# Modulated linear attention block followed by a top-2 mixture of experts

A Trainium2 kernel in raw Bass, and a series of changes to it. Each change is traced through the code, then its result is given.

The first pass streams 32 token tiles through layer-norm statistics on the vector engine, normalisation on the scalar engine and per-batch Gram products on the tensor engine. Meanwhile `wg` chunks are loaded into the `stage_g` ring, and `split_high` and `split_low` turn them into `wg_hi` and `wg_lo`. The attention stage works on the Gram matrices and ends in `c_mat` and `c0_bc`, after which a second pass applies them per tile and forms the router scores. Routing tables and a loop over expert tiles follow. Each engine runs its own instruction stream, and semaphore counts such as `xhat_done`, `wg_in`, `wghi_done` and `wglo_done` order the engines and the buffer reuse.

## The inputs

The reference program's inputs, by name, type and shape:

~~~text
L0_attn_x: float32 [4, 1024, 256]
L0_attn_Wqkv_w: float32 [768, 256]
L0_attn_Wqkv_b: float32 [768]
L0_attn_gn_w: float32 [256]
L0_attn_gn_b: float32 [256]
L0_attn_out_w: float32 [256, 256]
L0_attn_out_b: float32 [256]
L0_ffn_W_A: float32 [8, 64, 256]
L0_ffn_W_B: float32 [8, 512, 64]
L0_ffn_W_up: float32 [8, 512, 256]
L0_ffn_W_down: float32 [8, 256, 512]
L0_c: float32 [4, 256]
L0_wmod: float32 [256, 1536]
~~~

## The kernel

This version passes the check below. Parts that the changes do not touch are left out, as marked.

~~~python
from contextlib import ExitStack
import concourse.bass as bass
from concourse import mybir
P = 128
ALU = mybir.AluOpType
ACT = mybir.ActivationFunctionType
F32 = mybir.dt.float32
F32R = mybir.dt.float32r
I32 = mybir.dt.int32
U32 = mybir.dt.uint32
AX_X = mybir.AxisListType.X
BATCH, SEQ, D = 4, 1024, 256
HEADS = 32
HEAD = D // HEADS
EXPERTS, TOPK, RANK, FF = 8, 2, 64, 512
EPS = 1e-5
GATE_MIN = 0.25
HC = D // P
FC = FF // P
TB = SEQ // P
TILES = BATCH * TB
TOKENS = BATCH * SEQ
ETILES = (TOPK * TOKENS + EXPERTS * (P - 1)) // P
XBUFS = 4
X1BUFS = 8
HALF = (FF + RANK) // 2
UA_W = EXPERTS * HC * 2 * HALF
B_W = EXPERTS * FF
G_W = UA_W + B_W
D_W = EXPERTS * FC * D
G_CHUNKS = TILES
G_CHUNK = G_W // G_CHUNKS
G_EVERY = 2
G_FIRST = TILES // G_EVERY
G_LATER = (G_CHUNKS - G_FIRST) // (2 * BATCH)
D_CHUNK = D_W // TILES
GBUFS = 4
MVBUFS = 4
E_LAG = 3
LOG_P = P.bit_length() - 1
OUT_LAG = E_LAG + 2
EARLY = TILES - TB
GROUP = 4
GROUPS = TOPK * TILES // GROUP
TABLE_BUFS = 4
ROWBUFS = 4
POOL_CONSTS = 8
ZEROS_SET = 4
STAT_MU, STAT_SQ, STAT_SCALE, STAT_SHIFT = 2, 8, 10, 12
ROUTE_CONSTS = 6
class Region:
    def __init__(self, nc, base, end):
        self.nc, self.at, self.end = nc, base, end
    def take(self, name, shape, dt=F32):
        size = 4
        for n in shape[1:]:
            size *= n
        t = self.nc.alloc_sbuf_tensor_at(name, shape, dt, offset=self.at)
        self.at += -(-size // 64) * 64
        assert self.at <= self.end, (name, self.at, self.end)
        return t
    def rewind(self, at):
        self.at = at
def build(nc, x, c_t, wmod, wqkv_t, wq, bq_cols, bkv_row, gn_cols, wo_t, out_b, wg, wd, out):
    h2_dram = nc.dram_tensor("h2_rows", [TOKENS, 2 * D], F32).ap()
    mod_dram = nc.dram_tensor("mod_rows", [BATCH, 4, D], F32).ap()
# ... lines 67 to 69 left out
    with ExitStack() as ctx:
        def sem(name):
            return ctx.enter_context(nc.semaphore(name))
        ps = ctx.enter_context(nc.psum_tensor("ps", [P, 8, 512], F32))
# ... lines 74 to 293 left out
        def gram_copies(b):
            g = ps[:, 2 * b:2 * b + 2, :]
            return ((g12[:, b, :], g[:, 0, P:D]), (xs_raw[:, b, 0:1], g[:, 0, D:D + 1]),
                    (xs_raw[:, b, 1:2], g[:, 1, P:P + 1]))
        def gram_scalings(b):
            g = ps[:, 2 * b:2 * b + 2, :]
            return ((gram[:, b, 0, :], g[:, 0, 0:D + 1], sc_cols[:, HC, b:b + 1]),
                    (gram[:, b, 1, P:D + 1], g[:, 1, 0:P + 1], sc_cols[:, HC + 1, b:b + 1]))
        def token_steps(eng, step, lag, alone=1, between={}):
            for t in range(alone * TB):
                step(t // TB, t % TB, lambda n, t=t: t >= n)
                if t in between:
                    between[t]()
            with eng.Fori(alone, BATCH) as b:
                for k in range(TB):
                    step(b, k, lambda n: True)
            for k in range(lag):
                step(BATCH, k, lambda n, k=k: n > k)
                if TILES + k in between:
                    between[TILES + k]()
        def chunk_of(b, k):
            return b * (TB // G_EVERY) + k // G_EVERY, k // G_EVERY % GBUFS
        def up_banks(par):
            return ps[:, 5 * par:5 * par + 2, :]
        def back(b, k, n):
            return (b, k - n) if k >= n else (b - 1, k - n + TB)
        def table_steps(eng, step):
            for g in range(TABLE_BUFS):
                step(g, g, True, False)
            with eng.Fori(1, GROUPS // TABLE_BUFS - 1) as m:
                for g in range(TABLE_BUFS):
                    step(m * TABLE_BUFS + g, g, False, False)
            for g in range(TABLE_BUFS):
                step(GROUPS - TABLE_BUFS + g, g, False, g == TABLE_BUFS - 1)
        UNROLL = 2 * ROWBUFS
        PEEL = ETILES % UNROLL
        assert PEEL > OUT_LAG
        def expert_steps(eng, step, lag, enter=lambda s, n: None):
            enter(0, PEEL)
            for s in range(PEEL):
                step(s, s % ROWBUFS, lambda n, s=s: s >= n, lambda n, bufs, s=s: (s - n) // bufs)
            with eng.Fori(0, (ETILES - PEEL) // UNROLL) as m:
                enter(m * UNROLL + PEEL, UNROLL)
                for j in range(UNROLL):
                    step(m * UNROLL + (PEEL + j), (PEEL + j) % ROWBUFS, lambda n: True,
                         lambda n, bufs, j=j: m * (UNROLL // bufs) + (PEEL + j - n) // bufs)
            enter(ETILES, lag)
            for s in range(ETILES, ETILES + lag):
                step(s, s % ROWBUFS, lambda n, s=s: s - n < ETILES, lambda n, bufs, s=s: (s - n) // bufs)
        block = ctx.enter_context(nc.Block())
        @block.sync
        def _(sp):
            def first_pass(b, k, have):
                t = b * TB + k
                if have(X1BUFS):
                    sp.wait_ge(xhat_done, t - X1BUFS + 1)
                sp.dma_start(x1_bufs[k % X1BUFS], x_v[:, bass.ds(b, 1), k, :]).then_inc(x1_in[k % X1BUFS], 16)
                if k % G_EVERY == 0:
                    n, buf = chunk_of(b, k)
                    if have(GBUFS * G_EVERY):
                        sp.wait_ge(wglo_done, n - GBUFS + 1)
                    sp.dma_start(stage_g[:, buf, :], wg[:, bass.ds(n * G_CHUNK, G_CHUNK)]).then_inc(wg_in[buf], 16)
            def modulation_weights(part):
                w = slice(0, 2 * D) if part == 0 else slice(2 * D, 6 * D)
                sp.dma_start(wmod_sb[:, :, w], wmod[:, :, w]).then_inc(wmod_in, 16)
            def load(dst, src, done):
                return lambda: sp.dma_start(dst[:], src).then_inc(done, 16)
            token_steps(sp, first_pass, 0, 2, {
                3: lambda: modulation_weights(0), 5: load(wqkv_sb, wqkv_t, qkv_in),
# ... lines 363 to 365 left out
            for n in range(G_FIRST, G_CHUNKS):
                sp.wait_ge(wglo_done, n - GBUFS + 1)
                sp.dma_start(stage_g[:, n % GBUFS, :], wg[:, n * G_CHUNK:(n + 1) * G_CHUNK])\
                  .then_inc(wg_in[n % GBUFS], 16)
            sp.wait_ge(mod_out, 16)
            for b in range(BATCH):
# ... lines 372 to 374 left out
            sp.wait_ge(xhat_done, TILES)
            sp.wait_ge(wglo_done, G_CHUNKS)
            sp.dma_start(sb_bc[:], mod_dram[:, 1, :].partition_broadcast(P)).then_inc(sb_in, 16)
            def second_pass(b, k, have):
# ... lines 379 to 390 left out
                if have(0):
                    if have(2):
                        sp.wait_ge(d_wlo, t - 1)
                    sp.dma_start(stage_d[:, k % 2, :], wd[:, bass.ds(t * D_CHUNK, D_CHUNK)])\
                      .then_inc(wd_in[k % 2], 16)
            token_steps(sp, second_pass, 6)
            for i in range(2):
                sp.wait_ge(e_out[i], 16 * ((ETILES - i + 1) // 2))
# ... lines 399 to 404 left out
        def _(act):
# ... lines 406 to 409 left out
            def split_high(n, buf, uses):
                act.wait_ge(wg_in[buf], 16 * uses)
                act.activation(wg_hi[:, bass.ds(n * G_CHUNK, G_CHUNK)], stage_g[:, buf, :], ACT.Copy)\
                   .then_inc(wghi_done, 1)
            def first_pass(b, k, have):
                t = b * TB + k
                i, o = k % 2, 1 - k % 2
                if have(1):
                    act.wait_ge(mv_done, t)
                    act.activation(std[:, o:o + 1], mv[:, (k - 1) % MVBUFS, 1:2], ACT.Sqrt, bias=eps_col[:, 0:1])\
                       .then_inc(std_done, 1)
                if have(3):
                    act.wait_ge(nmr_done, t - 2)
                    if have(5):
                        act.wait_ge(gram_done, t - 4)
                    act.activation(xhat[:, o, 0:D], x1_bufs[(k - 3) % X1BUFS][:, 0, :], ACT.Identity,
                                   scale=rstd1[:, bass.ds(t - 3, 1)], bias=nmr1[:, bass.ds(t - 3, 1)])\
                       .then_inc(xhat_done, 1)
                if have(0) and k % G_EVERY == 0:
                    n, buf = chunk_of(b, k)
                    split_high(n, buf, b * (TB // G_EVERY // GBUFS) + k // G_EVERY // GBUFS + 1)
            token_steps(act, first_pass, 3, 2)
            act.wait_ge(mod_cols, 2)
            for b in range(0, BATCH, 2):
                act.wait_ge(gram_done, TB * (b + 1))
                for out_, in_ in gram_copies(b):
                    act.activation(out_, in_, ACT.Copy)
                for i, (out_, in_, scale) in enumerate(gram_scalings(b)):
                    ins = act.activation(out_, in_, ACT.Copy, scale=scale)
                ins.then_inc(att_ev["gram_a"], 1)
            for b in range(BATCH):
                act.wait_ge(att_pe["g21"], b + 1)
                act.activation(gram[:, b, 1, 0:P], bank[4 + b][:, 0:P], ACT.Copy, scale=sc_cols[:, HC + 1, b:b + 1])
                act.activation(xs_row[0:1, b, :], bank[4 + b][0:1, P:3 * P], ACT.Copy).then_inc(att_ev["g21"], 1)
            for b in range(BATCH):
                act.wait_ge(att_pe["p1"], b + 1)
                for i in range(HC):
                    ins = act.activation(p1[:, b, i, :], bank[b][:, i * D:(i + 1) * D], ACT.Copy,
                                         scale=sc_cols[:, HC + i, b:b + 1])
                ins.then_inc(att_ev["p1"], 1)
                for n in range(G_FIRST + G_LATER * b, G_FIRST + G_LATER * (b + 1)):
                    split_high(n, n % GBUFS, n // GBUFS + 1)
            act.wait_ge(mod_out, 16)
            act.wait_ge(bkv_in, 16 * BATCH)
            for b in range(BATCH):
                act.wait_ge(att_pe["acn"], b + 1)
                act.activation(a_cn[:, b, :, :], bank[b][:, :].rearrange("p (i d) -> p i d", i=HC), ACT.Copy)\
                   .then_inc(att_ev["acn"], 1)
            for n in range(G_FIRST + G_LATER * BATCH, G_CHUNKS):
                split_high(n, n % GBUFS, n // GBUFS + 1)
            for b in range(BATCH):
                act.wait_ge(att_pe["cols"], b + 1)
                act.activation(cols[:, b, :], bank[4 + b][:, 0:6], ACT.Copy).then_inc(att_ev["cols"], 1)
            act.wait_ge(stat_pe, 2)
            act.activation(stat[:, 5, :, :], bank[1][:, 0:BATCH * HC].rearrange("p (b j) -> p b j", b=BATCH),
                           ACT.Sqrt, bias=eps_col[:, 0:1]).then_inc(stat_std, 1)
            act.wait_ge(stat_step, STAT_SCALE)
            for b in range(BATCH):
                for j in range(HC):
                    ins = act.activation(a_cn[:, b, j, :], a_cn[:, b, j, :], ACT.Copy, scale=stat[:, 6, b, j:j + 1])
                ins.then_inc(att_ev["scaled"], 1)
            def second_pass(b, k, have):
                t = b * TB + k
                i, o = k % 2, 1 - k % 2
                if have(5):
                    act.wait_ge(d_th, t - 4)
                    if have(7):
                        act.wait_ge(d_gate, t - 6)
                    act.activation(hd_hi[:, o, :, :], bank[2][:, 0:D].rearrange("p (i q) -> p i q", i=HC), ACT.Copy)\
                       .then_inc(d_hi, 1)
# ... lines 480 to 485 left out
                if have(0):
                    act.wait_ge(x2_in[k % XBUFS], 16 * (TB // XBUFS * b + k // XBUFS + 1))
                    if have(2):
                        act.wait_ge(d_tx, t - 1)
                    act.activation(xhat[:, i, 0:D], xbuf[:, k % XBUFS, :], ACT.Identity, scale=rstd1[:, bass.ds(t, 1)],
                                   bias=nmr1[:, bass.ds(t, 1)]).then_inc(d_xhat, 1)
                if have(1):
                    act.wait_ge(d_tx, t)
# ... lines 494 to 503 left out
            def scores(first, last):
                act.wait_ge(d_sum, last)
                act.activation(ssum[:, first:last, :], ssum[:, first:last, :], ACT.Sqrt).then_inc(scores_done, 1)
            token_steps(act, second_pass, 6, 1, {TILES: lambda: scores(0, EARLY)})
            scores(EARLY, TILES)
            act.wait_ge(diff_done, 1)
            act.activation(weight[:, 1, :], weight[:, 0, :], ACT.Exp).then_inc(exp_done, 1)
            def table_values(g, buf, first, last):
                act.wait_ge(cols_done, g + 1)
                for j in range(GROUP):
                    ins = act.activation(col_values[:, buf, j, 0, :], in_col[:, buf, j, :], ACT.Copy,
                                         scale=values[:, bass.ds(g * GROUP + j, 1)])
                ins.then_inc(col_value_done, 1)
# ... lines 517 to 552 left out
        def _(pe):
            def transpose(out_, in_):
                return pe.transpose(out_, in_, ident[0:in_.shape[0], 0:in_.shape[0]])
            def modulation_columns():
                pe.wait_ge(cond_act, 1)
                pe.wait_ge(wmod_in, 16)
                for q in range(2 * HC):
                    for i in range(HC):
                        ins = pe.matmul(bank[6][:, q * BATCH:(q + 1) * BATCH], wmod_sb[:, i, q * P:(q + 1) * P],
                                        cs_sb[:, i, :], start=(i == 0), stop=(i == HC - 1))
                ins.then_inc(mod_prod, 1)
            def biases_q():
                pe.wait_ge(mod_cols, 1)
                pe.wait_ge(qkv_in, 3 * 16)
                for j in range(HC):
                    for i in range(HC):
                        ins = pe.matmul(bank[5][:, j * BATCH:(j + 1) * BATCH], wqkv_sb[:, i, j * P:(j + 1) * P],
                                        sc_cols[:, i, :], start=(i == 0), stop=(i == HC - 1))
                ins.then_inc(bias_prod, 1)
            def biases_kv(i):
                ins = pe.matmul(bank[7][0:BATCH, :], sc_cols[:, i, :], wqkv_sb[:, i, D:3 * D],
                                start=(i == 0), stop=(i == HC - 1))
                if i == HC - 1:
                    ins.then_inc(bias_prod, 1)
            def banks_free():
                pe.wait_ge(mod_cols, 2)
                pe.wait_ge(bias_set, 2)
            def first_pass(b, k, have):
                t = b * TB + k
                xb = xhat[:, k % 2, :]
                pe.wait_ge(xhat_done, t + 1)
                pe.matmul(ps[:, bass.ds(2 * b, 1), 0:D + 1], xb[:, 0:P], xb[:, 0:D + 1],
                          start=(k == 0), stop=(k == TB - 1))
                pe.matmul(ps[:, bass.ds(2 * b + 1, 1), 0:P + 1], xb[:, P:D], xb[:, P:D + 1],
                          start=(k == 0), stop=(k == TB - 1)).then_inc(gram_done, 1)
            token_steps(pe, first_pass, 0, 2, {4: modulation_columns, 8: biases_q, 9: lambda: biases_kv(0),
                                               11: lambda: biases_kv(1), 15: banks_free})
            pe.wait_ge(const_set, POOL_CONSTS)
            pe.wait_ge(att_ev["gram_a"], BATCH // 2)
            pe.wait_ge(att_ev["gram_v"], BATCH // 2)
            for b in range(BATCH):
                transpose(bank[4 + b][:, 0:P], g12[:, b, :])
                for i in range(HC):
                    ins = transpose(bank[4 + b][0:1, (i + 1) * P:(i + 2) * P], xs_raw[:, b, i:i + 1])
                ins.then_inc(att_pe["g21"], 1)
            pe.wait_ge(wmod_in, 32)
            for n in range(4):
                for i in range(HC):
                    ins = pe.matmul(bank[n][0:BATCH, 0:D], cs_sb[:, i, :], wmod_sb[:, i, (n + 2) * D:(n + 3) * D],
                                    start=(i == 0), stop=(i == HC - 1))
                ins.then_inc(mod_prod, 1)
            pe.wait_ge(bkv_in, 16 * BATCH)
            for b in range(BATCH):
                pe.wait_ge(mod_rows, b + 1)
                pe.wait_ge(att_ev["g21"], b + 1)
                for i in range(HC):
                    for m in range(HC):
                        pe.matmul(bank[b][:, i * D:(i + 1) * D], gram[:, b, m, i * P:(i + 1) * P],
# ... lines 611 to 660 left out
                ins.then_inc(att_pe["cols"], 1)
            for n, (row, step) in enumerate(((1, STAT_MU), (4, STAT_SQ))):
                pe.wait_ge(stat_step, step)
                pe.matmul(bank[n][:, 0:BATCH * HC], headavg[:], stat[:, row, :, :].rearrange("p b j -> p (b j)"),
                          start=True, stop=True).then_inc(stat_pe, 1)
            pe.wait_ge(stat_std, 1)
            pe.wait_ge(stat_step, STAT_SHIFT)
            for b in range(BATCH):
                pe.wait_ge(att_ev["scaled"], b + 1)
                for i in range(HC):
                    for j in range(HC):
                        ins = pe.matmul(bank[b][:, i * D:(i + 1) * D], a_cn[:, b, j, i * P:(i + 1) * P], wo_sb[:, j, :],
                                        start=(j == 0), stop=(j == HC - 1))
                ins.then_inc(att_pe["c"], 1)
                pe.wait_ge(att_ev["ones"], b + 1)
                for j in range(HC):
                    ins = pe.matmul(bank[4 + b][:, 0:D], p1[:, b, j, 0:P], wo_sb[:, j, :],
                                    start=(j == 0), stop=(j == HC - 1))
                ins.then_inc(att_pe["c0"], 1)
            pe.wait_ge(att_ev["c0"], BATCH)
            pe.wait_ge(att_ev["c"], BATCH)
            pe.wait_ge(wglo_done, G_CHUNKS)
            def three(out_, hi, lo, w_hi, w_lo, first, last):
                pe.matmul(out_, hi, w_hi, start=first, stop=False)
                pe.matmul(out_, hi, w_lo, start=False, stop=False)
                return pe.matmul(out_, lo, w_hi, start=False, stop=last)
            def second_pass(b, k, have):
                t = b * TB + k
                i, o = k % 2, 1 - k % 2
                if have(1):
                    pe.wait_ge(d_xhat, t)
                    if have(2):
                        pe.wait_ge(d_xt, t - 1)
                    transpose(bank[0][:, 0:P], xhat[:, o, 0:P])
                    transpose(bank[0][:, P:D], xhat[:, o, P:D]).then_inc(d_tx, 1)
                if have(2):
                    bo, _ = back(b, k, 2)
                    pe.wait_ge(d_xt, t - 1)
                    if have(3):
                        pe.wait_ge(d_x2, t - 2)
                    for m in range(HC):
                        ins = pe.matmul(bank[1][:, 0:D], xt[:, m, :], c_mat[:, bass.ds(bo, 1), m, :],
                                        start=(m == 0), stop=(m == HC - 1))
                    ins.then_inc(d_c, 1)
                def gates(m):
                    w_hi, w_lo = (w[:, 0:UA_W].rearrange("p (e m c k) -> p m e c k", e=EXPERTS, m=HC, c=2)
                                  [:, m, :, :, FF // 2:HALF] for w in (wg_hi, wg_lo))
                    return three(bank[3 + o][:, :].rearrange("p (e c r) -> p e c r", e=EXPERTS, c=2),
                                 hd_hi[:, o, m, :], hd_lo[:, o, m, :], w_hi, w_lo, m == 0, m == HC - 1)
# ... lines 710 to 720 left out
                if have(5):
                    gates(1).then_inc(d_gate, 1)
            token_steps(pe, second_pass, 5)
            pe.wait_ge(pick_done, 1)
            pe.wait_ge(route_pool, ROUTE_CONSTS)
# ... lines 726 to 728 left out
            def table_products(g, buf, first, last):
                pe.wait_ge(rows_done, g + 1)
                pe.wait_ge(col_value_done, g + 1)
                pe.wait_ge(col_weight_done, g + 1)
                for j in range(GROUP):
                    ins = pe.matmul(bank[7][:, 0:2 * ETILES], in_row[:, buf, j, :],
                                    col_values[:, buf, j, :, :].rearrange("p v t -> p (v t)"),
                                    start=(first and buf == 0 and j == 0), stop=(last and j == GROUP - 1))
                ins.then_inc(table_pe, 1)
# ... lines 738 to 741 left out
            def load_experts(s, n):
                experts[:] = nc.values_load_multi_w_load_instructions(
                    tile_expert[0:1, bass.ds(s, E_LAG + n)], engines=[mybir.EngineType.PE], min_val=0,
                    max_val=EXPERTS - 1, skip_runtime_bounds_check_because="counts of thresholds among EXPERTS - 1")[1]
            def expert_step(s, k, have, taken):
# ... lines 747 to 750 left out
                def gate_product():
                    pe.wait_ge(e_gtlo, s)
                    w = bass.ds(w_g * FF + UA_W, FF)
                    pe.matmul(bank[2][:, :], gt[:, o, :], wg_hi[:, w], start=True, stop=False)
                    pe.matmul(bank[2][:, :], gt[:, o, :], wg_lo[:, w], start=False, stop=True).then_inc(e_g, 1)
                if have(0):
                    pe.wait_ge(e_rows[k], 16 * (taken(0, ROWBUFS) + 1))
# ... lines 758 to 778 left out
                if have(0):
                    if not have(1):
                        pe.wait_ge(e_lo, s + 1)
                    for c in range(2):
                        for m in range(HC):
                            if have(1) and c == 1 and m == HC - 1:
                                gate_product()
                            w = bass.ds(w_up * (HC * 2 * HALF) + (m * 2 + c) * HALF, HALF)
                            ins = three(up_banks(par)[:, c, 0:HALF], h_hi[:, par, m, :], h_lo[:, par, m, :],
                                        wg_hi[:, w], wg_lo[:, w], m == 0, m == HC - 1)
                    ins.then_inc(e_up, 1)
                elif have(1):
# ... lines 791 to 793 left out
        def _(dve):
# ... lines 795 to 799 left out
            def then(ins, s):
                count[s.name] = count.get(s.name, 0) + 1
                ins.then_inc(s, 1)
                dve.wait_ge(s, count[s.name])
            def modulation_columns():
                dve.wait_ge(mod_prod, 1)
                v = bank[6][:, 0:2 * HC * BATCH].rearrange("p (q b) -> p q b", b=BATCH)
                dve.tensor_copy(sc_cols[:, 0:HC, :], v[:, 0:HC, :]).then_inc(mod_cols, 1)
                dve.tensor_scalar(sc_cols[:, HC:2 * HC, :], v[:, HC:2 * HC, :], 1.0, None, ALU.add).then_inc(mod_cols, 1)
            def biases():
                dve.wait_ge(qkv_in, 3 * 16)
                dve.wait_ge(bias_prod, 2)
                dve.tensor_tensor(bq_all[:], bank[5][:, 0:HC * BATCH].rearrange("p (j b) -> p j b", b=BATCH),
                                  bq_c[:].unsqueeze(2).to_broadcast([P, HC, BATCH]), ALU.add).then_inc(bias_set, 1)
                dve.tensor_tensor(bkv_rows[:], bank[7][0:BATCH, :], brow[:], ALU.add).then_inc(bias_set, 1)
            def split_low(n, buf):
                dve.wait_ge(wghi_done, n + 1)
                chunk = bass.ds(n * G_CHUNK, G_CHUNK)
                dve.tensor_tensor(wg_lo[:, chunk], stage_g[:, buf, :], wg_hi[:, chunk].bitcast(F32),
                                  ALU.subtract).then_inc(wglo_done, 1)
            def first_pass(b, k, have):
                t = b * TB + k
                i, o = k % 2, 1 - k % 2
                if have(0):
                    dve.wait_ge(x1_in[k % X1BUFS], 16 * (TB // X1BUFS * b + k // X1BUFS + 1))
                    dve.bn_stats(bn[:, i, :], x1_bufs[k % X1BUFS][:, 0, :]).then_inc(bn_done, 1)
                if have(1) and (k - 1) % G_EVERY == 0:
                    split_low(*chunk_of(b, k - 1))
                if have(0):
                    dve.wait_ge(bn_done, t + 1)
                if have(2):
                    dve.wait_ge(rstd_done, t - 1)
                    dve.scalar_tensor_tensor(out=nmr1[:, bass.ds(t - 2, 1)], in0=mv[:, (k - 2) % MVBUFS, 0:1], scalar=-1.0,
                                             in1=rstd1[:, bass.ds(t - 2, 1)], op0=ALU.mult, op1=ALU.mult)\
                       .then_inc(nmr_done, 1)
                if have(0):
                    dve.bn_aggr(mv[:, k % MVBUFS, :], bn[:, i, :]).then_inc(mv_done, 1)
                if have(1):
                    dve.wait_ge(std_done, t)
                    dve.reciprocal(rstd1[:, bass.ds(t - 1, 1)], std[:, o:o + 1]).then_inc(rstd_done, 1)
            token_steps(dve, first_pass, 2, 2, {9: modulation_columns, 15: biases})
            for b in range(1, BATCH, 2):
                dve.wait_ge(gram_done, TB * (b + 1))
                for out_, in_ in gram_copies(b):
                    dve.tensor_copy(out_, in_)
                for out_, in_, scale in gram_scalings(b):
                    ins = dve.tensor_scalar(out_, in_, scale, None, ALU.mult)
                ins.then_inc(att_ev["gram_v"], 1)
            for n in range(4):
                dve.wait_ge(mod_prod, n + 2)
                dve.tensor_copy(mod_sb[:, n * D:(n + 1) * D], bank[n][0:BATCH, 0:D]).then_inc(mod_rows, 1)
            dve.wait_ge(bkv_in, 16 * BATCH)
            for b in range(BATCH):
                dve.wait_ge(att_pe["rv"], b + 1)
                dve.scalar_tensor_tensor(out=rv_row[0:1, b, :], in0=bkv[0:1, b, D:2 * D], scalar=float(SEQ),
                                         in1=bank[4 + b][0:1, 0:D], op0=ALU.mult, op1=ALU.add)\
                   .then_inc(att_ev["rv"], 1)
                for n in range(G_FIRST + G_LATER * b, G_FIRST + G_LATER * (b + 1)):
                    split_low(n, n % GBUFS)
            for b in range(BATCH):
                dve.wait_ge(att_pe["kv"], b + 1)
                dve.tensor_tensor(kv[:, b, :, :], bank[4 + b][:, 0:D].rearrange("p (j q) -> p j q", j=HC),
                                  headmask[:].unsqueeze(1).to_broadcast([P, HC, P]), ALU.mult)\
                   .then_inc(att_ev["kv"], 1)
            dve.wait_ge(mod_out, 16)
            for b in range(BATCH):
                dve.wait_ge(att_pe["anc"], b + 1)
                dve.tensor_copy(a_nc[:, b, :, :], bank[4 + b][:, :].rearrange("p (i d) -> p i d", i=HC))\
                   .then_inc(att_ev["anc"], 1)
            for b in range(BATCH):
                for n in range(G_FIRST + G_LATER * (BATCH + b), G_FIRST + G_LATER * (BATCH + b + 1)):
                    split_low(n, n % GBUFS)
                dve.wait_ge(att_pe["prod"], b + 1)
                for i in range(HC):
                    ins = dve.scalar_tensor_tensor(out=p1[:, b, i, :], in0=bank[b][:, i * D:(i + 1) * D],
                                                   scalar=sc_cols[:, HC + i, b:b + 1], in1=a_nc[:, b, i, :],
                                                   op0=ALU.mult, op1=ALU.mult)
                ins.then_inc(att_ev["prod"], 1)
            dve.wait_ge(att_ev["cols"], BATCH)
            a0, axs, sq = cols[:, :, 0:2], cols[:, :, 2:4], cols[:, :, 4:6]
            mean, mu, var, dev, dev2, std_, scale, shift = (stat[:, n, :, :] for n in range(8))
            def spread(col):
                return gn_c[:, col, :].unsqueeze(1).to_broadcast([P, BATCH, HC])
            def heads(n):
                return bank[n][:, 0:BATCH * HC].rearrange("p (b j) -> p b j", b=BATCH)
            dve.wait_ge(attw_in, 4 * 16)
            then(dve.tensor_scalar(mean, axs, 1.0 / SEQ, None, ALU.mult), stat_step)
            then(dve.scalar_tensor_tensor(out=mu, in0=axs, scalar=1.0 / SEQ, in1=a0, op0=ALU.mult, op1=ALU.add), stat_step)
            assert count[stat_step.name] == STAT_MU
            then(dve.tensor_tensor(dev, mean, mean, ALU.mult), stat_step)
            then(dve.scalar_tensor_tensor(out=var, in0=sq, scalar=1.0 / SEQ, in1=dev, op0=ALU.mult, op1=ALU.subtract),
                 stat_step)
            dve.wait_ge(stat_pe, 1)
            then(dve.tensor_tensor(dev, mu, heads(0), ALU.subtract), stat_step)
            then(dve.tensor_tensor(mean, a0, heads(0), ALU.subtract), stat_step)
            then(dve.tensor_tensor(dev, dev, dev, ALU.mult), stat_step)
            then(dve.scalar_tensor_tensor(out=dev2, in0=var, scalar=0.0, in1=dev, op0=ALU.max, op1=ALU.add), stat_step)
            assert count[stat_step.name] == STAT_SQ
            dve.wait_ge(stat_std, 1)
            then(dve.reciprocal(scale, std_), stat_step)
            then(dve.tensor_tensor(scale, scale, spread(0), ALU.mult), stat_step)
            assert count[stat_step.name] == STAT_SCALE
            then(dve.tensor_tensor(shift, mean, scale, ALU.mult), stat_step)
            then(dve.tensor_tensor(shift, shift, spread(1), ALU.add), stat_step)
            assert count[stat_step.name] == STAT_SHIFT
            dve.wait_ge(ga_in, 16)
            for b in range(BATCH):
                dve.wait_ge(att_pe["c"], b + 1)
                for i in range(HC):
                    ins = dve.scalar_tensor_tensor(out=c_mat[:, b, i, :], in0=bank[b][:, i * D:(i + 1) * D],
                                                   scalar=sc_cols[:, HC + i, b:b + 1], in1=ga_bc[:, b, :],
                                                   op0=ALU.mult, op1=ALU.mult)
                ins.then_inc(att_ev["c"], 1)
                dve.wait_ge(att_pe["c0"], b + 1)
                dve.tensor_tensor(c0_bc[:, b, :], bank[4 + b][:, 0:D], outb_bc[:], ALU.add).then_inc(att_ev["c0a"], 1)
                dve.wait_ge(att_ev["c0a"], b + 1)
                dve.tensor_tensor(c0_bc[:, b, :], c0_bc[:, b, :], ga_bc[:, b, :], ALU.mult).then_inc(att_ev["c0"], 1)
            def second_pass(b, k, have):
                t = b * TB + k
# ... lines 919 to 921 left out
                if have(5):
                    dve.wait_ge(d_hi, t - 4)
                    dve.tensor_tensor(hd_lo[:, o, :, :], bank[2][:, 0:D].rearrange("p (i q) -> p i q", i=HC),
                                      hd_hi[:, o, :, :].bitcast(F32), ALU.subtract).then_inc(d_lo, 1)
                if have(3):
                    dve.bn_aggr(mv2[:, o, :], bn2[:, o, :]).then_inc(d_mv, 1)
                if have(6):
                    dve.wait_ge(d_sq, t - 5)
# ... lines 930 to 942 left out
                if have(3):
# ... lines 944 to 947 left out
                    dve.tensor_scalar(h2[:, o, :], x2buf[:, o, :], mv2[:, o, 0:1], rstd2[:, o:o + 1],
                                      ALU.subtract, ALU.mult).then_inc(d_xn, 1)
                if have(2):
                    dve.wait_ge(d_x2, t - 1)
# ... lines 952 to 957 left out
            def best(first, last):
                for t in range(first, last):
                    ins = dve.max(top[:, t, :], ssum[:, t, :])
                ins.then_inc(top_done, 1)
            def best_index(first, last):
                for t in range(first, last):
                    ins = dve.max_index(topi[:, t, :], top[:, t, :], ssum[:, t, :])
                ins.then_inc(top_done, 1)
            def best_early():
                dve.wait_ge(scores_done, 1)
                best(0, EARLY // 2)
            def best_early_index():
                dve.wait_ge(top_done, 1)
                best_index(0, EARLY // 2)
            def best_middle():
                best(EARLY // 2, EARLY)
            def best_middle_index():
                dve.wait_ge(top_done, 3)
                best_index(EARLY // 2, EARLY)
# ... lines 977 to 986 left out
            dve.wait_ge(d_h2, TILES)
            dve.tensor_tensor(weight[:, 0, :], top[:, :, 1], top[:, :, 0], ALU.subtract).then_inc(diff_done, 1)
            dve.memset(zeros[:], 0.0)
            then(dve.tensor_copy(topf[:], topi[:, :, 0:TOPK].rearrange("p t c -> p c t")), route_step)
# ... lines 991 to 1031 left out
            def table_onehots(g, buf, first, last):
                if not first:
                    dve.wait_ge(table_pe, g - TABLE_BUFS + 1)
                for part, width, out_, done in ((1, ETILES, in_col, cols_done), (0, P, in_row, rows_done)):
                    shape = [P, GROUP, width]
                    dve.tensor_tensor(out_[:, buf, :, :], iota_row[:, 0:width].unsqueeze(1).to_broadcast(shape),
                                      slot_f[:, part, bass.ds(g * GROUP, GROUP)].unsqueeze(2).to_broadcast(shape),
                                      ALU.is_equal).then_inc(done, 1)
# ... lines 1040 to 1054 left out
            def expert_step(s, k, have, taken):
# ... lines 1056 to 1062 left out
                if have(2):
                    dve.wait_ge(e_silu, s - 1)
                    dve.tensor_tensor(hidden[:, par, :].rearrange("p (c f) -> p c f", c=2), up_banks(par)[:, :, 0:FF // 2],
                                      silu[:].rearrange("p (c f) -> p c f", c=2), ALU.mult).then_inc(e_act, 1)
                if have(0):
                    dve.wait_ge(e_hi, s + 1)
                    dve.tensor_tensor(h_lo[:, par, :, :], bank[4][:, 0:D].rearrange("p (i q) -> p i q", i=HC),
                                      h_hi[:, par, :, :].bitcast(F32), ALU.subtract).then_inc(e_lo, 1)
                if have(3):
                    dve.wait_ge(e_y, s - 2)
                    dve.wait_ge(e_gate, s - 2)
                    if have(5):
                        dve.wait_ge(e_out[o], 16 * taken(3, 2))
                    dve.tensor_tensor(y[:, o, :], bank[7][:, 0:D], gate[:, o, :], ALU.mult).then_inc(e_ys, 1)
                if have(1):
                    dve.wait_ge(e_gthi, s)
# ... lines 1079 to 1081 left out
                if have(2):
                    dve.wait_ge(e_ahi, s - 1)
                    dve.tensor_tensor(act_lo[:], bank[3][:, :].rearrange("p (c q) -> p c q", c=FC),
                                      act_hi[:].bitcast(F32), ALU.subtract).then_inc(e_alo, 1)
            expert_steps(dve, expert_step, E_LAG)
        @block.gpsimd
        def _(pool):
# ... lines 1089 to 1111 left out
            pool.tensor_scalar(row_cb, row_cb, 1.0, None, ALU.add).then_inc(mod_step, 1)
            pool.tensor_scalar(mod_sign[:], gates, 0.0, 2.0, ALU.is_ge, ALU.mult).then_inc(mod_step, 1)
            pool.wait_ge(mod_step, 2)
            pool.tensor_scalar(mod_sign[:], mod_sign[:], -1.0, None, ALU.add).then_inc(mod_step, 1)
            pool.wait_ge(mod_step, 3)
            pool.tensor_tensor(mod_abs[:], mod_sign[:], gates, ALU.mult).then_inc(mod_step, 1)
            pool.wait_ge(mod_step, 4)
            pool.tensor_scalar(mod_abs[:], mod_abs[:], GATE_MIN, None, ALU.max).then_inc(mod_step, 1)
            pool.wait_ge(mod_step, 5)
            pool.tensor_tensor(gates, mod_sign[:], mod_abs[:], ALU.mult).then_inc(mod_step, 1)
            pool.wait_ge(mod_step, 6)
            pool.dma_start(mod_dram.rearrange("b r d -> b (r d)"), mod_sb[:]).then_inc(mod_out, 16)
# ... lines 1124 to 1132 left out
            def second_pass(b, k, have):
# ... lines 1134 to 1147 left out
                if have(3):
# ... lines 1149 to 1154 left out
                    pool.sem_inc(pool_past, 1)
                    pool.tensor_tensor(hk, hk, cb_bc[:, bass.ds(bo, 1), :], ALU.mult).then_inc(d_h2m, 1)
            token_steps(pool, second_pass, 4)
            for i in range(2):
# ... lines 1159 to 1173 left out
            def table_weights(g, buf, first, last):
                pool.wait_ge(cols_done, g + 1)
                pool.sem_inc(pool_past, 1)
                w = weight[:].rearrange("p c t -> p (c t)")[:, bass.ds(g * GROUP, GROUP)]
                pool.tensor_tensor(col_values[:, buf, :, 1, :], in_col[:, buf, :, :],
                                   w.unsqueeze(2).to_broadcast([P, GROUP, ETILES]), ALU.mult)\
                    .then_inc(col_weight_done, 1)
# ... lines 1181 to 1210 left out
def kernel(**inputs):
# ... lines 1212 to 1215 left out
    def halves(m):
        return np.ascontiguousarray(m.reshape(-1, P, m.shape[-1]).transpose(1, 0, 2))
# ... lines 1218 to 1238 left out
    for name, v in arrays.items():
        arrays[name] = v = np.ascontiguousarray(v)
        args[name] = nc.dram_tensor(f"in_{name}", v.shape, mybir.dt.from_np(v.dtype), kind="ExternalInput").ap()
    args["out"] = nc.dram_tensor("out_0", (TOKENS + P, D), F32, kind="ExternalOutput").ap()
# ... lines 1243 to 1246 left out
~~~

## The check

Each version is built for the chip and then run in the instruction-level simulator with its race detector on. The run must end, and the outputs must be finite and agree with the reference within bounds. A version can fail by a data race (a PSUM bank conflict among them), a semaphore race, a deadlock, NaN or inf, wrong values, a read of memory that it has not written, or a refusal by the build. The simulator fills memory that was never written with NaN and refuses most reads of bytes that still belong to an earlier tile.

## Change 1, to the kernel above

~~~diff
--- before.py
+++ after.py
@@ -30,7 +30,7 @@
 D_W = EXPERTS * FC * D
 G_CHUNKS = TILES
 G_CHUNK = G_W // G_CHUNKS
-G_EVERY = 2
+G_EVERY = 4
 G_FIRST = TILES // G_EVERY
 G_LATER = (G_CHUNKS - G_FIRST) // (2 * BATCH)
 D_CHUNK = D_W // TILES
~~~

The change streams one `wg` chunk every four tiles of the first pass instead of every two, and keeps four `stage_g` buffers. Two things are to be checked: whether the buffer from `chunk_of` is the one that the `wglo_done` wait on chunk `n - GBUFS` frees, and whether the use count given to `split_high` makes its `wg_in` wait cover the load of its own chunk.

With `G_EVERY = 4`, `TB // G_EVERY` is 2, so `chunk_of` gives chunk `2b + k // 4` and buffer `k // 4 % 4`, which is only 0 or 1. Buffer 0 takes chunks 0, 2, 4 and 6. The guard is now `have(16)`, so chunk 2, loaded at tile 8, has no `wglo_done` wait, and later waits in the pass name chunk `n - 4` although chunk `n - 2` was the last occupant. Chunk 2's write is still ordered: `xhat_done` at 1 follows `nmr_done` at 1, which the vector engine raises after splitting chunk 0.

In the use count, 8 // 4 // 4 and 7 // 4 // 4 are both 0, so it is 1 for every chunk of the pass. Chunk 2's load takes `wg_in[0]` from 16 to 32, but `split_high(2, 0, 1)` waits for 16, which chunk 0 already supplied. The activation reads buffer 0 while the DMA may be writing it.

A second fault follows the pass: chunk 10 is buffer 2's first load, worth 16, yet its split waits for 48. Tile 8 comes earlier, so the unordered read is met first.

Verdict: it fails with a data race.

Result: the version failed with a data race.

~~~text
RaceCondition: Single-core race (core 0)
READ(stage_g_86) without proper synchronization with prior op WRITE(stage_g_86) that updates wg_in0 to 32, but this READ only waited on wg_in0 >= 16. The prior op is SDMA packets on HWDGE queue of SP (qSPDynamicHW) engines 0,1,2,3,4,5,6,7,8,9,10,11,12,13,14,15 (#15 on engine 0).
Prior Instruction I-172 :  SP DMACopy out=[dt.float32@stage_g_86_set:[[1664, 128], [1, 416]]] in=[dt.float32@in_wg_set+832:[[13312, 128], [1, 416]]] queue=qSPDynamicHW mode=Copy oob_is_err=True cce_op=AluOpType.bypass single_packet=False ant_dge_precooked=True  update:S[wg_in0]+=16
Current Instruction I-653 : ACT Activation wait:S[wg_in0]>=16 out=[dt.float32r@wg_hi_69_set+832:[[13312, 128], [1, 416]]] in=[dt.float32@stage_g_86_set:[[1664, 128], [1, 416]], 0, 1, 0] func=ActivationFunctionType.Copy  update:S[wghi_done]++1
~~~

## Change 2, to the kernel above

This one passes the check and is taken as given; a later change starts from it.

~~~diff
--- before.py
+++ after.py
@@ -32,7 +32,6 @@
 G_CHUNK = G_W // G_CHUNKS
 G_EVERY = 2
 G_FIRST = TILES // G_EVERY
-G_LATER = (G_CHUNKS - G_FIRST) // (2 * BATCH)
 D_CHUNK = D_W // TILES
 GBUFS = 4
 MVBUFS = 4
@@ -447,7 +446,7 @@
                     ins = act.activation(p1[:, b, i, :], bank[b][:, i * D:(i + 1) * D], ACT.Copy,
                                          scale=sc_cols[:, HC + i, b:b + 1])
                 ins.then_inc(att_ev["p1"], 1)
-                for n in range(G_FIRST + G_LATER * b, G_FIRST + G_LATER * (b + 1)):
+                for n in range(G_FIRST + 2 * b, G_FIRST + 2 * b + 2):
                     split_high(n, n % GBUFS, n // GBUFS + 1)
             act.wait_ge(mod_out, 16)
             act.wait_ge(bkv_in, 16 * BATCH)
@@ -455,7 +454,7 @@
                 act.wait_ge(att_pe["acn"], b + 1)
                 act.activation(a_cn[:, b, :, :], bank[b][:, :].rearrange("p (i d) -> p i d", i=HC), ACT.Copy)\
                    .then_inc(att_ev["acn"], 1)
-            for n in range(G_FIRST + G_LATER * BATCH, G_CHUNKS):
+            for n in range(G_FIRST + 2 * BATCH, G_CHUNKS):
                 split_high(n, n % GBUFS, n // GBUFS + 1)
             for b in range(BATCH):
                 act.wait_ge(att_pe["cols"], b + 1)
@@ -854,7 +853,7 @@
                 dve.scalar_tensor_tensor(out=rv_row[0:1, b, :], in0=bkv[0:1, b, D:2 * D], scalar=float(SEQ),
                                          in1=bank[4 + b][0:1, 0:D], op0=ALU.mult, op1=ALU.add)\
                    .then_inc(att_ev["rv"], 1)
-                for n in range(G_FIRST + G_LATER * b, G_FIRST + G_LATER * (b + 1)):
+                for n in range(G_FIRST + 2 * b, G_FIRST + 2 * b + 2):
                     split_low(n, n % GBUFS)
             for b in range(BATCH):
                 dve.wait_ge(att_pe["kv"], b + 1)
@@ -867,7 +866,7 @@
                 dve.tensor_copy(a_nc[:, b, :, :], bank[4 + b][:, :].rearrange("p (i d) -> p i d", i=HC))\
                    .then_inc(att_ev["anc"], 1)
             for b in range(BATCH):
-                for n in range(G_FIRST + G_LATER * (BATCH + b), G_FIRST + G_LATER * (BATCH + b + 1)):
+                for n in range(G_FIRST + 2 * (BATCH + b), G_FIRST + 2 * (BATCH + b) + 2):
                     split_low(n, n % GBUFS)
                 dve.wait_ge(att_pe["prod"], b + 1)
                 for i in range(HC):
~~~

## Change 3, to the kernel above

~~~diff
--- before.py
+++ after.py
@@ -585,8 +585,8 @@
                           start=(k == 0), stop=(k == TB - 1))
                 pe.matmul(ps[:, bass.ds(2 * b + 1, 1), 0:P + 1], xb[:, P:D], xb[:, P:D + 1],
                           start=(k == 0), stop=(k == TB - 1)).then_inc(gram_done, 1)
-            token_steps(pe, first_pass, 0, 2, {4: modulation_columns, 8: biases_q, 9: lambda: biases_kv(0),
-                                               11: lambda: biases_kv(1), 15: banks_free})
+            token_steps(pe, first_pass, 0, 2, {4: modulation_columns, 9: biases_q, 10: lambda: biases_kv(0),
+                                               12: lambda: biases_kv(1), 15: banks_free})
             pe.wait_ge(const_set, POOL_CONSTS)
             pe.wait_ge(att_ev["gram_a"], BATCH // 2)
             pe.wait_ge(att_ev["gram_v"], BATCH // 2)
@@ -679,7 +679,7 @@
                 ins.then_inc(att_pe["c0"], 1)
             pe.wait_ge(att_ev["c0"], BATCH)
             pe.wait_ge(att_ev["c"], BATCH)
-            pe.wait_ge(wglo_done, G_CHUNKS)
+            pe.wait_ge(wglo_done, TILES)
             def three(out_, hi, lo, w_hi, w_lo, first, last):
                 pe.matmul(out_, hi, w_hi, start=first, stop=False)
                 pe.matmul(out_, hi, w_lo, start=False, stop=False)
~~~

The change issues `biases_q` and both `biases_kv` calls one tile later on the tensor engine, and writes its `wglo_done` wait with `TILES` instead of `G_CHUNKS`. Two things are to be checked: whether `bias_prod` reaches 2 without needing anything that follows the vector engine's `biases` after tile 15, and whether `TILES` equals the number of `wglo_done` increments that complete `wg_lo`.

`biases_q` and `biases_kv(1)` each raise `bias_prod` once, now after tensor-engine tiles 9 and 12. `biases_q` waits for `mod_cols` at 1, which the vector engine raises after its step 9 from a product issued after tensor tile 4, and for `qkv_in` at 48, which the kernel above already met after tile 8. Tile 12 needs `xhat_done` at 13. The scalar engine raises that in step 15, behind `mv_done` at 15 and `nmr_done` at 13, both from vector step 14, and `gram_done` at 11, from tensor tile 10. All of these precede the wait in `biases`, so `bias_prod` reaches 2. The products use banks 5 and 7 while tiles 8 to 15 accumulate in banks 2 and 3, and `banks_free` still holds tile 16 until `bias_set` is 2.

`TILES` is 4 * 8 = 32, and `G_CHUNKS = TILES`. `split_low` raises `wglo_done` once per chunk: four chunks per batch in the first pass make 16, two per batch after the `rv` waits make 8, and two per batch before the `prod` waits make 8. The total is 32, so the wait still covers all of `wg_lo`.

Verdict: it passes the check.

Result: the version passed the check.

## Change 4, on top of change 2

~~~diff
--- before.py
+++ after.py
@@ -584,8 +584,8 @@
                           start=(k == 0), stop=(k == TB - 1))
                 pe.matmul(ps[:, bass.ds(2 * b + 1, 1), 0:P + 1], xb[:, P:D], xb[:, P:D + 1],
                           start=(k == 0), stop=(k == TB - 1)).then_inc(gram_done, 1)
-            token_steps(pe, first_pass, 0, 2, {4: modulation_columns, 8: biases_q, 9: lambda: biases_kv(0),
-                                               11: lambda: biases_kv(1), 15: banks_free})
+            token_steps(pe, first_pass, 0, 2, {4: modulation_columns, 9: biases_q, 10: lambda: biases_kv(0),
+                                               12: lambda: biases_kv(1), 15: banks_free})
             pe.wait_ge(const_set, POOL_CONSTS)
             pe.wait_ge(att_ev["gram_a"], BATCH // 2)
             pe.wait_ge(att_ev["gram_v"], BATCH // 2)
@@ -822,21 +822,24 @@
                 if have(0):
                     dve.wait_ge(x1_in[k % X1BUFS], 16 * (TB // X1BUFS * b + k // X1BUFS + 1))
                     dve.bn_stats(bn[:, i, :], x1_bufs[k % X1BUFS][:, 0, :]).then_inc(bn_done, 1)
-                if have(1) and (k - 1) % G_EVERY == 0:
-                    split_low(*chunk_of(b, k - 1))
-                if have(0):
-                    dve.wait_ge(bn_done, t + 1)
-                if have(2):
-                    dve.wait_ge(rstd_done, t - 1)
-                    dve.scalar_tensor_tensor(out=nmr1[:, bass.ds(t - 2, 1)], in0=mv[:, (k - 2) % MVBUFS, 0:1], scalar=-1.0,
-                                             in1=rstd1[:, bass.ds(t - 2, 1)], op0=ALU.mult, op1=ALU.mult)\
-                       .then_inc(nmr_done, 1)
-                if have(0):
-                    dve.bn_aggr(mv[:, k % MVBUFS, :], bn[:, i, :]).then_inc(mv_done, 1)
                 if have(1):
                     dve.wait_ge(std_done, t)
                     dve.reciprocal(rstd1[:, bass.ds(t - 1, 1)], std[:, o:o + 1]).then_inc(rstd_done, 1)
-            token_steps(dve, first_pass, 2, 2, {9: modulation_columns, 15: biases})
+                if have(1):
+                    dve.wait_ge(wghi_done, t)
+                    chunk = bass.ds((t - 1) * G_CHUNK, G_CHUNK)
+                    dve.tensor_tensor(wg_lo[:, chunk], stage_g[:, (k - 1) % GBUFS, :], wg_hi[:, chunk].bitcast(F32),
+                                      ALU.subtract).then_inc(wglo_done, 1)
+                if have(0):
+                    dve.wait_ge(bn_done, t + 1)
+                if have(1):
+                    dve.wait_ge(rstd_done, t)
+                    dve.scalar_tensor_tensor(out=nmr1[:, bass.ds(t - 1, 1)], in0=mv[:, o, 0:1], scalar=-1.0,
+                                             in1=rstd1[:, bass.ds(t - 1, 1)], op0=ALU.mult, op1=ALU.mult)\
+                       .then_inc(nmr_done, 1)
+                if have(0):
+                    dve.bn_aggr(mv[:, i, :], bn[:, i, :]).then_inc(mv_done, 1)
+            token_steps(dve, first_pass, 1, 2, {9: modulation_columns, 15: biases})
             for b in range(1, BATCH, 2):
                 dve.wait_ge(gram_done, TB * (b + 1))
                 for out_, in_ in gram_copies(b):
~~~

The change moves the bias products one tile later and rewrites the vector engine's `first_pass` to split a chunk every tile, compute `nmr1` one tile earlier and index `mv` by parity. Two things are to be checked: whether `split_high` can raise `wghi_done` to `t` before the `bn_aggr` that follows that wait, and whether the `mv` slot written is the one the `Sqrt` activation reads.

In the first pass `split_high` still runs only where `k % G_EVERY == 0`, so `wghi_done` is 1 after scalar step 0, 2 after step 2 and 3 after step 4. Vector steps 1 and 2 wait for 1 and 2, which arrive. Step 3 waits for 3, but scalar step 4 first waits for `mv_done` at 4, and that comes from the `bn_aggr` behind the vector engine's own wait. This is a circle, yet step 3 reaches that wait only after `dve.wait_ge(std_done, t)` with t = 3, so the third `Sqrt` runs before it.

`bn_aggr` now writes `mv[:, i, :]` with `i = k % 2`, so tiles 0, 1 and 2 fill slots 0, 1 and 0. The scalar engine still reads `mv[:, (k - 1) % MVBUFS, 1:2]` with `MVBUFS = 4`. Scalar steps 1 and 2 read slots 0 and 1, which hold tiles 0 and 1. In step 3, `mv_done` at 3 releases the `Sqrt`, which reads slot 2. Tile 2's statistics went to slot 0, so the activation reads a slot that `bn_aggr` has not written.

Verdict: it reads memory that it has not written, or goes out of bounds.

Result: the version read memory that it had not written, or went out of bounds.

~~~text
RuntimeError: Attempt to read data for sbuf tensor mv_82 (id: 39) accessed memory that's uninitialized
~~~
